# A change to a kernel

A Trainium2 kernel in raw Bass. Each change is traced through the code before it is run; then its result is given, and at the end why.

## The inputs

From the reference program:

~~~python
kernel_name = 'mk_early_fusion_embed_d1_tok_img1024_r4_407cf3'
~~~

The reference program's inputs, by name, type and shape:

~~~text
x: float32 [8, 1, 256, 256]
x_txt: int32 [8, 128]
L0_tok_vector_field: float32 [256, 256, 2]
L0_tok_nabla_w: float32 [2, 1, 3, 3]
L0_tok_div_w: float32 [1, 2, 3, 3]
L0_txt_emb: float32 [8000, 256]
L0_txt_Wq: float32 [4, 256, 256]
L0_txt_Wk: float32 [4, 256, 256]
L0_txt_Wv: float32 [4, 256, 256]
L0_txt_Wc: float32 [4, 256, 256]
L0_txt_W1: float32 [4, 256, 1024]
L0_txt_b1: float32 [4, 1024]
L0_txt_W2: float32 [4, 1024, 256]
L0_txt_b2: float32 [4, 256]
L0_txt_g1: float32 [4, 256]
L0_txt_be1: float32 [4, 256]
L0_txt_g2: float32 [4, 256]
L0_txt_be2: float32 [4, 256]
L0_attn_sink_bias: float32 []
L0_attn_Wq: float32 [256, 256]
L0_attn_bq: float32 [256]
L0_attn_Wk: float32 [64, 256]
L0_attn_bk: float32 [64]
L0_attn_Wv: float32 [64, 256]
L0_attn_bv: float32 [64]
L0_attn_Wo: float32 [256, 256]
L0_attn_bo: float32 [256]
L0_ffn_W_fc: float32 [1024, 256]
L0_ffn_W_proj: float32 [256, 1024]
~~~

## The kernel

This version passes the check below. Parts that the changes do not touch are left out, as marked.

~~~python
from contextlib import ExitStack
import concourse.bass as bass
from concourse import mybir
F32 = mybir.dt.float32
BF16 = mybir.dt.bfloat16
I32 = mybir.dt.int32
U32 = mybir.dt.uint32
ALU = mybir.AluOpType
ACT = mybir.ActivationFunctionType
AX = mybir.AxisListType
P = 128
B, IMG = 8, 256
D, KC = 256, 2
SEQ = 128
VOCAB = 8000
LAYERS, TH, TKD, M = 4, 16, 16, 1024
MC = M // P
TOK = IMG + SEQ
TT = TOK // P
WIN, FH, FKV, HD = 64, 8, 2, 32
EPS = 1e-5
ITERS = 10
PAIRS = B // 2
RPP = IMG // 64
SLOTS = 2 * ITERS
HALF = 8
MASKED = -65536.0
STEPS = 5
SCALE_T = float(TKD) ** -0.5
SCALE_F = float(HD) ** -0.5
ORDER = [("A", 0), ("A", 1), ("F", 0), ("A", 2), ("F", 1), ("A", 3), ("F", 2), ("F", 3)]
def build(nc, d, out):
    with ExitStack() as ctx:
        def sb(name, shape, dt=F32):
            return ctx.enter_context(nc.sbuf_tensor(name, shape, dt))
        def ps(name, shape, dt=F32):
            return ctx.enter_context(nc.psum_tensor(name, shape, dt))
        def sem(name):
            return ctx.enter_context(nc.semaphore(name))
        filtered = nc.dram_tensor("filtered", (2, B, IMG, IMG), F32, kind="Internal").ap()
        ident = sb("ident", [P, P])
# ... lines 42 to 44 left out
        edge = sb("edge", [1, P])
        ones = sb("ones", [P, 4 * P])
        mask = sb("mask", [P, 2, 4, P], BF16)
        head_mask = sb("head_mask", [P, 2])
        pow_half = sb("pow_half", [P, 4])
        row_mask = sb("row_mask", [P, 4])
        bq_m = sb("bq_m", [P, KC, 4])
# ... lines 52 to 63 left out
        w_attn = sb("w_attn", [P, KC, 4 * D])
        w1 = sb("w1", [P, KC, M])
        w2 = sb("w2", [P, MC, D])
        vecs = sb("vecs", [P, 5, D])
        b1 = sb("b1", [P, MC])
        hT = sb("hT", [P, KC, D])
        qm = sb("qm", [P, 2, KC, D])
        kT = sb("kT", [P, KC, D])
        v = sb("v", [P, 2, TH, TKD + 1])
        prob = sb("prob", [P, 2, HALF, P])
        probT = sb("probT", [P, HALF, P])
        neg_max = sb("neg_max", [P, 2, HALF])
        rden = sb("rden", [P, TH])
        attn = sb("attn", [P, 2, D])
        attnT = sb("attnT", [P, KC, D])
        hidT = sb("hidT", [P, MC, D])
        stats = sb("stats", [P, TT, 6])
# ... lines 81 to 101 left out
        bo_f = sb("bo_f", [P, D])
        sink = sb("sink", [P, 1])
        x = sb("x", [P, 2, TT, D])
        xn = sb("xn", [P, TT, D])
        xnT = sb("xnT", [P, KC, WIN + TOK])
        kT_f = sb("kT_f", [P, FKV, WIN + TOK])
        v_f = sb("v_f", [P, 2 * TT, FKV, HD + 1])
        sink_e = sb("sink_e", [P, 2, FH])
        rmax = sb("rmax", [P, 2, FH])
        den = sb("den", [P, FH])
        rden_f = sb("rden_f", [P, FH])
        attn_f = sb("attn_f", [P, TT, D])
        attnT_f = sb("attnT_f", [P, KC, TOK])
        xn2 = sb("xn2", [P, 2, TT, D])
        xn2T = sb("xn2T", [P, KC, TOK])
        hid_f = o_all[:, :, :, :].rearrange("p a r c -> p (a r c)")[:, 0:MC * TOK].rearrange("p (m t) -> p m t", m=MC)
        qz = f3[:, :, :, :].rearrange("p a r c -> p (a r c)")[:, 0:4 * KC * TOK].rearrange("p (r c t) -> p r c t", r=4, c=KC)
        spare = vf[:, :, :, :].rearrange("p a r c -> p (a r c)")
# ... lines 120 to 127 left out
        rows2 = lambda t: t.rearrange("p (r c) -> p r c", r=2)
        hid_flat = hidT[:].rearrange("p m n -> p (m n)")
        gen_vf = [rows2(hid_flat[:, 512 * k:512 * k + 512]) for k in range(2)]
        gen_q, gen_t = rows2(hid_flat[:, 1024:1536]), rows2(hid_flat[:, 1536:2048])
        qm_flat = qm[:].rearrange("p a c n -> p (a c n)")
        gen_g = [rows2(qm_flat[:, 512 * k:512 * k + 512]) for k in range(2)]
        probT_flat = probT[:].rearrange("p h k -> p (h k)")
        gen_o, gen_w = rows2(probT_flat[:, 0:512]), rows2(probT_flat[:, 512:1024])
        halo = ps("halo", [P, 2, IMG])
        ps_s = [ps(f"ps_s{i}", [P, HALF, P]) for i in range(2)]
        ps_t = ps("ps_t", [P, 2, 512])
        ps_m = ps("ps_m", [P, 512])
        s_flat = [t[:, :, :].rearrange("p h k -> p (h k)") for t in ps_s]
        quad = [s_flat[0][:, 0:512], s_flat[0][:, 512:1024], s_flat[1][:, 0:512], s_flat[1][:, 512:1024]]
# ... lines 142 to 144 left out
        names = [
            "l_vec", "l_attn", "l_w1", "l_w2", "l_bc", "l_tok", "l_img", "l_fus", "st_img", "st_out", "g_emb",
            "l_taps",
            "c_pool", "c_scaled", "c_idx", "c_general",
            "pe_hT", "pe_q", "pe_k", "pe_v", "pe_s", "pe_pT", "pe_o", "pe_oT", "pe_wc", "pe_h1T", "pe_ff1", "pe_ff2",
            "act_hT", "act_q", "act_k", "act_v", "act_exp", "act_pT", "act_oT", "act_h1T", "act_ff1",
            "dve_max", "dve_attn", "dve_wc", "dve_ln1", "dve_ff2", "h_ready", "dve_stat", "pool_rstd", "pool_eps",
            "pe_halo", "act_tanh", "act_img", "dve_flux", "dve_div",
            "f_xt", "f_xnT_ps", "f_xnT", "f_q_ps", "f_q", "f_k_ps", "f_k", "f_v_ps", "f_v", "f_s", "f_max", "f_exp", "f_sink",
# ... lines 154 to 159 left out
        s = {n: sem(n) for n in names}
        l_x = [sem(f"l_x{j}") for j in range(2)]
        block = ctx.enter_context(nc.Block())
        def head_of(g, hh):
            return 8 * (hh // 2 % 2) + 2 * (2 * g + hh // 4) + hh % 2
        @block.sync
        def _(sp):
            sp.dma_start(taps[:, 0:18], d["nabla_w"].partition_broadcast(P)).then_inc(s["l_taps"], 16)
# ... lines 168 to 242 left out
        def _(pool):
            c = 0
            def const(ins):
                nonlocal c
                ins.then_inc(s["c_pool"], 1)
                c += 1
                pool.wait_ge(s["c_pool"], c)
            const(pool.memset(ones[:], 1.0))
            const(pool.memset(mask[:], 0.0))
            const(pool.affine_select(out=ident[:], in_=ones[:, 0:P], compare_op=ALU.is_equal, fill=0.0, base=0, pattern=[[-1, P]], channel_multiplier=1))
            const(pool.tensor_copy(ident_h[:], ident[:]))
            const(pool.affine_select(out=up_shift[:], in_=ones[:, 0:P], compare_op=ALU.is_equal, fill=0.0, base=-1, pattern=[[-1, P]], channel_multiplier=1))
            const(pool.affine_select(out=down_shift[:], in_=ones[:, 0:P], compare_op=ALU.is_equal, fill=0.0, base=1, pattern=[[-1, P]], channel_multiplier=1))
            const(pool.memset(up_shift[:, 63:64], 0.0))
            const(pool.memset(down_shift[:, 64:65], 0.0))
            const(pool.memset(edge[:], 0.0))
            const(pool.memset(edge[:, 63:64], -1.0))
            const(pool.memset(edge[:, 127:128], -1.0))
            const(pool.memset(pow_half[:], -0.5))
            const(pool.memset(eps_c[:], EPS))
            for first in range(2):
                for half in range(2):
                    m = mask[64 * half:64 * half + 64, first]
                    const(pool.affine_select(out=m, in_=m, compare_op=ALU.is_gt, fill=MASKED, base=0, pattern=[[0, 4], [1, P]], channel_multiplier=-1))
                    const(pool.affine_select(out=m, in_=m, compare_op=ALU.is_ge, fill=MASKED, base=WIN, pattern=[[0, 4], [-1, P]], channel_multiplier=1))
                    if first and half == 0:
                        const(pool.affine_select(out=m, in_=m, compare_op=ALU.is_ge, fill=MASKED, base=-WIN, pattern=[[0, 4], [1, P]], channel_multiplier=0))
            for t in (v[:, :, :, TKD:], v_f[:, :, :, HD:]):
                const(pool.memset(t, 1.0))
            for t in (xnT[:, :, 0:WIN], kT_f[:, :, 0:WIN], p0[:, :, 0:1]):
                const(pool.memset(t, 0.0))
            const(pool.memset(u[:, :, IMG:], -1.0))
            pool.wait_ge(s["c_idx"], 1)
            for b in range(B):
                pool.indirect_dma_start(h[:, b, :], None, d["emb"], bass.IndirectOffsetOnAxis(ap=tok_idx[:, b:b + 1], axis=0)).then_inc(s["g_emb"], 16)
            with pool.Fori(0, 2 * LAYERS * PAIRS) as n:
                pool.wait_ge(s["dve_stat"], n + 1)
                pool.tensor_tensor(var_eps[:, 0:2], mv[:, 0:2, 1], eps_c[:, 0:2], ALU.add).then_inc(s["pool_eps"], 1)
                pool.wait_ge(s["pool_eps"], n + 1)
                pool.tensor_tensor(rstd[:, 0:2], var_eps[:, 0:2], pow_half[:, 0:2], ALU.pow).then_inc(s["pool_rstd"], 1)
            with pool.Fori(0, 2 * B) as n:
                pool.wait_ge(s["f_stat"], n + 1)
                pool.tensor_tensor(var_eps[:], mv[:, :, 1], eps_c[:, 0:TT], ALU.add).then_inc(s["f_eps"], 1)
                pool.wait_ge(s["f_eps"], n + 1)
                pool.tensor_tensor(rstd[:], var_eps[:], pow_half[:, 0:TT], ALU.pow).then_inc(s["f_rstd"], 1)
        N_CONST = 13 + 9 + 2 + 3 + 1
        @block.tensor
        def _(pe_):
            mm, tr = pe_.matmul, pe_.transpose
            def filter_slot(l, k):
                if k % 2 == 0:
                    pe_.wait_ge(s["act_tanh"], ITERS * l + k // 2 + 1)
                    mm(halo[:, 0], up_shift[:], u[:, 0, 0:IMG], start=True, stop=False)
                    mm(halo[:, 0], edge[:], ones[0:1, 0:IMG], start=False, stop=True).then_inc(s["pe_halo"], 1)
                else:
                    pe_.wait_ge(s["dve_flux"], ITERS * l + k // 2 + 1)
                    mm(halo[:, 1], down_shift[:], p1[:, RPP - 1], start=True, stop=True).then_inc(s["pe_halo"], 1)
            def scores(l, i, n):
                t, g = n // 2, n % 2
                if n == 0:
                    pe_.wait_ge(s["act_q"], 4 * l + i + 1)
                    pe_.wait_ge(s["act_k"], 4 * l + i + 1)
                    pe_.wait_ge(s["act_v"], 4 * l + i + 1)
                for hh in (0, 4, 1, 5, 2, 6, 3, 7):
                    r, c, odd = 32 * (2 * g + hh // 4), hh // 2 % 2, hh % 2
                    last = mm(ps_s[g][:, hh], qm[r:r + 32, odd, c, P * t:P * t + P], kT[r:r + 32, c, P * t:P * t + P], start=True, stop=True)
                last.then_inc(s["pe_s"], 1)
            def turn_probs(l, i, n, done):
                pe_.wait_ge(s["act_exp"], 16 * l + 4 * i + n + 1)
                if n == 0:
                    pe_.wait_ge(s["dve_ff2"], 4 * l + done + 1)
                    pe_.wait_ge(s["dve_wc"], 4 * l + i + 1)
                for hh in range(HALF):
                    last = tr(t_heads[:, hh], prob[:, n % 2, hh], ident[:])
                last.then_inc(s["pe_pT"], 1)
            def attend(l, i, n):
                t, g = n // 2, n % 2
                pe_.wait_ge(s["act_pT"], 16 * l + 4 * i + n + 1)
                if n == 2:
                    pe_.wait_ge(s["dve_attn"], 8 * l + 2 * i + 1)
                for hh in range(HALF):
                    head = head_of(g, hh)
                    last = mm(ps_m[:, 17 * head:17 * head + 17], probT[:, hh], v[:, t, head], start=True, stop=True)
                if g == 1:
                    last.then_inc(s["pe_o"], 1)
            def part_a(l, i, done, slot):
                pe_.wait_ge(s["h_ready"], 4 * l + i + 1)
                pe_.wait_ge(s["l_attn"], 16 * l + 16)
                for t in range(2):
                    for c in range(KC):
                        last = tr(ps_m[:, D * c + P * t:D * c + P * t + P], h[:, 2 * i + t, P * c:P * c + P], ident[:])
                last.then_inc(s["pe_hT"], 1)
                pe_.wait_ge(s["act_hT"], 4 * l + i + 1)
                for w, dst, done_s in ((0, quad[0], s["pe_q"]), (1, quad[1], s["pe_k"])):
                    for m in range(KC):
                        for c in range(KC):
                            last = mm(dst[:, D * m:D * m + D], w_attn[:, c, D * w + P * m:D * w + P * m + P], hT[:, c], start=(c == 0), stop=(c == KC - 1))
                    last.then_inc(done_s, 1)
                for t in range(2):
                    for c in range(KC):
                        last = mm(quad[2][:, D * t:D * t + D], hT[:, c, P * t:P * t + P], w_attn[:, c, 2 * D:3 * D], start=(c == 0), stop=(c == KC - 1))
                last.then_inc(s["pe_v"], 1)
                scores(l, i, 0)
                scores(l, i, 1)
                filter_slot(l, slot)
                turn_probs(l, i, 0, done)
                attend(l, i, 0)
                scores(l, i, 2)
                filter_slot(l, slot + 1)
                turn_probs(l, i, 1, done)
                attend(l, i, 1)
                scores(l, i, 3)
                filter_slot(l, slot + 2)
                turn_probs(l, i, 2, done)
                attend(l, i, 2)
                turn_probs(l, i, 3, done)
                attend(l, i, 3)
                filter_slot(l, slot + 3)
                pe_.wait_ge(s["dve_attn"], 8 * l + 2 * i + 2)
                for t in range(2):
                    for c in range(KC):
                        last = tr(ps_m[:, D * c + P * t:D * c + P * t + P], attn[:, t, P * c:P * c + P], ident[:])
                last.then_inc(s["pe_oT"], 1)
                pe_.wait_ge(s["act_oT"], 4 * l + i + 1)
                for t in range(2):
                    for c in range(KC):
                        last = mm(ps_t[:, 1, D * t:D * t + D], attnT[:, c, P * t:P * t + P], w_attn[:, c, 3 * D:4 * D], start=(c == 0), stop=(c == KC - 1))
                last.then_inc(s["pe_wc"], 1)
            def part_f(l, i, slot):
                pe_.wait_ge(s["dve_ln1"], 4 * l + i + 1)
                for t in range(2):
                    for c in range(KC):
                        last = tr(ps_m[:, D * c + P * t:D * c + P * t + P], h[:, 2 * i + t, P * c:P * c + P], ident[:])
                last.then_inc(s["pe_h1T"], 1)
                pe_.wait_ge(s["act_h1T"], 4 * l + i + 1)
                pe_.wait_ge(s["l_w1"], 16 * l + 16)
                for m in range(MC):
                    for c in range(KC):
                        last = mm(quad[m // 2][:, D * (m % 2):D * (m % 2) + D], w1[:, c, P * m:P * m + P], hT[:, c], start=(c == 0), stop=(c == KC - 1))
                    if m % 2:
                        last.then_inc(s["pe_ff1"], 1)
                pe_.wait_ge(s["l_w2"], 16 * l + 16)
                pe_.wait_ge(s["dve_ff2"], 4 * l + i + 1)
                for t in range(2):
                    for m in range(MC):
                        if t == 0 and m % 2 == 0:
                            pe_.wait_ge(s["act_ff1"], 16 * l + 4 * i + m // 2 + 1)
                        last = mm(ps_t[:, 0, D * t:D * t + D], hidT[:, m, P * t:P * t + P], w2[:, m], start=(m == 0), stop=(m == MC - 1))
                last.then_inc(s["pe_ff2"], 1)
                filter_slot(l, slot)
            pe_.wait_ge(s["c_pool"], N_CONST)
            with pe_.Fori(0, LAYERS) as l:
                slot = done = 0
                for what, i in ORDER:
                    if what == "A":
                        part_a(l, i, done, slot)
                        slot += 4
                    else:
                        part_f(l, i, slot)
                        slot += 1
                        done += 1
            def tile_scores(n, t):
                bank = ps_s[t % 2]
                if t == 2:
                    pe_.wait_ge(s["f_exp"], TT * n + 1)
                m = mask[:, 1 if t == 0 else 0].rearrange("p a k -> p (a k)")
                for hb in range(2):
                    flat = bank[:, 4 * hb:4 * hb + 4].rearrange("p h k -> p (h k)")
                    mm(flat, ident_h[:], m, start=True, stop=False, skip_group_check=True)
                    for hh in range(4 * hb, 4 * hb + 4):
                        r, c = hh % 4, hh // 4
                        for half in range(2):
                            at = P * t + WIN * half
                            last = mm(bank[WIN * half:WIN * half + WIN, hh], qz[:, r, c, at:at + WIN], kT_f[:, c, at:at + P],
                                      start=False, stop=(hh % 4 == 3), skip_group_check=True)
                last.then_inc(s["f_s"], 1)
# ... lines 419 to 504 left out
        def _(act):
            A = act.activation
            pending = []
            def flush():
                while pending:
                    pending.pop(0)()
            def filter_slot(l, k):
                if k % 2 == 0:
                    return
                def later():
                    act.wait_ge(s["dve_div"], ITERS * l + k // 2 + 1)
                    if k < SLOTS - 1:
                        A(u[:, :, 0:IMG], fa, ACT.Tanh).then_inc(s["act_tanh"], 1)
                    else:
                        act.wait_ge(s["st_img"], 16 * l + 16)
                        A(f_out[:], fa, ACT.Copy, scale=2.0).then_inc(s["act_img"], 1)
                pending.append(later)
            def exps(l, i, n):
                act.wait_ge(s["dve_max"], 16 * l + 4 * i + n + 1)
                for hh in range(HALF):
                    last = A(prob[:, n % 2, hh], ps_s[n % 2][:, hh], ACT.Exp, bias=neg_max[:, n % 2, hh:hh + 1])
                last.then_inc(s["act_exp"], 1)
            def probs_out(l, i, n):
                act.wait_ge(s["pe_pT"], 16 * l + 4 * i + n + 1)
                A(probT[:].rearrange("p h k -> p (h k)"), t_flat, ACT.Copy).then_inc(s["act_pT"], 1)
            def part_a(l, i, slot):
                n = 4 * l + i + 1
                act.wait_ge(s["pe_hT"], n)
                A(hT[:].rearrange("p c n -> p (c n)"), ps_m[:], ACT.Copy).then_inc(s["act_hT"], 1)
                act.wait_ge(s["pe_q"], n)
                for odd in range(2):
                    last = A(qm[:, odd].rearrange("p c n -> p (c n)"), quad[0], ACT.Copy, scale=head_mask[:, odd:odd + 1])
                last.then_inc(s["act_q"], 1)
                act.wait_ge(s["pe_k"], n)
                A(kT[:].rearrange("p c n -> p (c n)"), quad[1], ACT.Copy).then_inc(s["act_k"], 1)
                act.wait_ge(s["pe_v"], n)
                for t in range(2):
                    last = A(v[:, t, :, 0:TKD], quad[2][:, D * t:D * t + D].rearrange("p (h k) -> p h k", h=TH), ACT.Copy)
                last.then_inc(s["act_v"], 1)
                flush()
                exps(l, i, 0)
                exps(l, i, 1)
                filter_slot(l, slot)
                probs_out(l, i, 0)
                flush()
                exps(l, i, 2)
                filter_slot(l, slot + 1)
                probs_out(l, i, 1)
                flush()
                exps(l, i, 3)
                filter_slot(l, slot + 2)
                probs_out(l, i, 2)
                probs_out(l, i, 3)
                flush()
                filter_slot(l, slot + 3)
                act.wait_ge(s["pe_oT"], n)
                A(attnT[:].rearrange("p c n -> p (c n)"), ps_m[:], ACT.Copy).then_inc(s["act_oT"], 1)
            def part_f(l, i, slot):
                n = 4 * l + i + 1
                act.wait_ge(s["l_bc"], 16 * l + 16)
                act.wait_ge(s["pe_h1T"], n)
                A(hT[:].rearrange("p c n -> p (c n)"), ps_m[:], ACT.Copy).then_inc(s["act_h1T"], 1)
                for m in range(MC):
                    if m % 2 == 0:
                        act.wait_ge(s["pe_ff1"], 16 * l + 4 * i + m // 2 + 1)
                    last = A(hidT[:, m], quad[m // 2][:, D * (m % 2):D * (m % 2) + D], ACT.Relu, bias=b1[:, m:m + 1])
                    if m % 2:
                        last.then_inc(s["act_ff1"], 1)
                flush()
                filter_slot(l, slot)
            act.wait_ge(s["c_general"], 1)
            with act.If(act.value_load(general[0:1, 0:1], min_val=0, max_val=1) > 0):
                own = gen_u[:, 1:3, 1:IMG + 1]
                def sigmoid(src, count):
                    act.wait_ge(s["gen_u_done"], count)
                    A(own, src, ACT.Tanh).then_inc(s["gen_tanh"], 1)
                    act.wait_ge(s["gen_tanh"], count)
                    A(own, own, ACT.Copy, scale=0.5, bias=0.5).then_inc(s["gen_u_done"], 1)
# ... lines 583 to 590 left out
                act.wait_ge(s["gen_st"], 16 * B)
            act.wait_ge(s["c_pool"], N_CONST)
            act.wait_ge(s["l_img"], 16 * 8)
            act.wait_ge(s["c_scaled"], 3)
            with act.Fori(0, LAYERS) as l:
                A(u[:, :, 0:IMG], o_all[:, bass.ds(l, 1)].rearrange("p a r c -> p (a r) c"), ACT.Tanh).then_inc(s["act_tanh"], 1)
                slot = 0
                for what, i in ORDER:
                    if what == "A":
                        part_a(l, i, slot)
                        slot += 4
                    else:
                        part_f(l, i, slot)
                        slot += 1
                flush()
            def tile_exps(n, t):
                act.wait_ge(s["f_max"], TT * n + t + 1)
                for hh in range(FH):
                    last = A(prob[:, t % 2, hh], ps_s[t % 2][:, hh], ACT.Exp, bias=neg_max[:, t % 2, hh:hh + 1])
                last.then_inc(s["f_exp"], 1)
                A(sink_e[:, t % 2], neg_max[:, t % 2], ACT.Exp, bias=sink[:]).then_inc(s["f_sink"], 1)
# ... lines 612 to 647 left out
        def _(dve):
            chain = [0]
            def tick(ins):
                chain[0] += 1
                ins.then_inc(s["chain"], 1)
                return chain[0]
            def link(ins):
                dve.wait_ge(s["chain"], tick(ins))
            def restart():
                dve.wait_ge(s["chain"], chain[0])
                dve.sem_clear(s["chain"])
                chain[0] = 0
# ... lines 660 to 678 left out
            with dve.If(dve.value_load(general[0:1, 0:1], min_val=0, max_val=1) > 0):
# ... lines 680 to 694 left out
                with dve.Fori(0, B) as b:
# ... lines 696 to 714 left out
                    dve.wait_ge(s["gen_u_done"], (ITERS + 1) * (b + 1) + 1)
                    ts(gen_w, gen_w, 2.0, None, ALU.mult).then_inc(s["gen_out"], 1)
                    dve.wait_ge(s["gen_st"], 16 * b + 16)
                    dve.sem_inc(s["gen_free"], 1)
            dve.wait_ge(s["l_img"], 16 * 8)
            link(ts(vq[:], vf[:], 0.25, None, ALU.mult))
            dve.wait_ge(s["c_pool"], N_CONST)
            for odd in range(2):
                hm = ident[:, :].rearrange("p (g o r) -> p g o r", o=2, r=TKD)[:, :, odd]
                tick(dve.tensor_reduce(head_mask[:, odd:odd + 1], hm, AX.XY, ALU.add))
            for r in range(4):
                tick(dve.tensor_reduce(row_mask[:, r:r + 1], ident[:, 32 * r:32 * r + 32], AX.X, ALU.add))
            dve.wait_ge(s["chain"], chain[0])
            link(ts(row_mask[:], row_mask[:], SCALE_F, None, ALU.mult))
            ts(head_mask[:], head_mask[:], SCALE_T, None, ALU.mult).then_inc(s["c_scaled"], 1)
            dve.wait_ge(s["l_fus"], 16 * 11)
            for m in range(KC):
                ts(bq_m[:, m], row_mask[:], bq_f[:, m:m + 1], None, ALU.mult).then_inc(s["c_scaled"], 1)
            dve.wait_ge(s["g_emb"], 16 * B)
            tt(h[:], h[:], pe[:].unsqueeze(1).to_broadcast([P, B, D]), ALU.add).then_inc(s["h_ready"], 4)
            dve.wait_ge(s["h_ready"], 4)
            def flux(l, k):
# ... lines 737 to 756 left out
            def filter_slot(l, k):
                if k % 2 == 0:
                    flux(l, k)
                else:
                    divergence(l, k)
            def head_max(l, i, n):
                dve.wait_ge(s["pe_s"], 16 * l + 4 * i + n + 1)
                link(dve.tensor_reduce(rmax[:, n % 2], ps_s[n % 2][:], AX.X, ALU.max))
                ts(neg_max[:, n % 2], rmax[:, n % 2], -1.0, None, ALU.mult).then_inc(s["dve_max"], 1)
            def normalise(l, i, t):
                dve.wait_ge(s["pe_o"], 8 * l + 2 * i + t + 1)
                o = ps_m[:, 0:17 * TH].rearrange("p (h k) -> p h k", h=TH)
                link(dve.reciprocal(rden[:].unsqueeze(2), o[:, :, TKD:]))
                tt(attn[:, t].rearrange("p (h k) -> p h k", h=TH), o[:, :, 0:TKD], rden[:].unsqueeze(2).to_broadcast([P, TH, TKD]), ALU.mult).then_inc(s["dve_attn"], 1)
            def moments(src, n, done):
                for t in range(n):
                    tick(dve.bn_stats(stats[:, t], src[:, t]))
                dve.wait_ge(s["chain"], chain[0])
                for t in range(n):
                    last = dve.bn_aggr(mv[:, t], stats[:, t])
                    tick(last) if t < n - 1 else last.then_inc(done, 1)
            def text_residual(n, i, ps_in, add, freed):
                hp = h[:, 2 * i:2 * i + 2]
                wide = lambda r: vecs[:, r].unsqueeze(1).to_broadcast([P, 2, D])
                tt(hp, ps_in.rearrange("p (t n) -> p t n", t=2), hp, ALU.add).then_inc(freed, 1)
                dve.wait_ge(freed, n + 1)
                if add is not None:
                    link(tt(hp, hp, wide(add), ALU.add))
                return hp, wide
            def finish_norm(l, i, order, hp, wide, gain, bias, done):
                moments(hp, 2, s["dve_stat"])
                dve.wait_ge(s["dve_stat"], 8 * l + order)
                dve.wait_ge(s["pool_rstd"], 8 * l + order)
                for t in range(2):
                    tick(ts(hp[:, t], hp[:, t], mv[:, t, 0:1], rstd[:, t:t + 1], ALU.subtract, ALU.mult))
                dve.wait_ge(s["chain"], chain[0])
                link(tt(hp, hp, wide(gain), ALU.mult))
                tt(hp, hp, wide(bias), ALU.add).then_inc(done, 1)
            restart()
            with dve.Fori(0, LAYERS) as l:
                link(dve.memset(q_st, 0.0))
                slot = order = 0
                for what, i in ORDER:
                    n = 4 * l + i + 1
                    order += 1
                    if what == "A":
                        head_max(l, i, 0)
                        head_max(l, i, 1)
                        filter_slot(l, slot)
                        head_max(l, i, 2)
                        filter_slot(l, slot + 1)
                        normalise(l, i, 0)
                        head_max(l, i, 3)
                        filter_slot(l, slot + 2)
                        normalise(l, i, 1)
                        filter_slot(l, slot + 3)
                        slot += 4
                        dve.wait_ge(s["l_vec"], 16 * l + 16)
                        dve.wait_ge(s["pe_wc"], n)
                        hp, wide = text_residual(n, i, ps_t[:, 1], None, s["dve_wc"])
                        finish_norm(l, i, order, hp, wide, 0, 1, s["dve_ln1"])
                    else:
                        filter_slot(l, slot)
                        slot += 1
                        dve.wait_ge(s["pe_ff2"], n)
                        dve.wait_ge(s["dve_ln1"], n)
                        hp, wide = text_residual(n, i, ps_t[:, 0], 2, s["dve_ff2"])
                        finish_norm(l, i, order, hp, wide, 3, 4, s["h_ready"])
                restart()
            def joined_norm(n, src, dst, count, done):
                moments(src, TT, s["f_stat"])
                dve.wait_ge(s["f_stat"], count)
                dve.wait_ge(s["f_rstd"], count)
                for t in range(TT):
                    last = ts(dst[:, t], src[:, t], mv[:, t, 0:1], rstd[:, t:t + 1], ALU.subtract, ALU.mult)
                    tick(last) if t < TT - 1 else last.then_inc(done, 1)
# ... lines 833 to 890 left out
def kernel(**inputs):
# ... lines 892 to 895 left out
    I = {k: np.asarray(v) for k, v in inputs.items()}
# ... lines 897 to 905 left out
    arrays = {
# ... lines 907 to 925 left out
        "bk_f": np.tile(a["bk"].reshape(FKV, HD), (1, 4)).T,
# ... lines 927 to 932 left out
    for name, arr in arrays.items():
        arr = np.ascontiguousarray(arr)
        feeds["in_" + name] = arr
        d[name] = nc.dram_tensor("in_" + name, arr.shape, _mybir.dt.from_np(arr.dtype), kind="ExternalInput").ap()
    out = nc.dram_tensor("out", (B, TOK, D), F32, kind="ExternalOutput").ap()
# ... lines 938 to 941 left out
~~~

## The check

Each version is built for the chip and then run in the instruction-level simulator with its race detector on. The run must end, and the outputs must be finite and agree with the reference within bounds. A version can fail by a data race, a semaphore race, a deadlock, NaN or inf, wrong values, a read of memory that it has not written, or a refusal by the build. The simulator fills memory that was never written with NaN and refuses most reads of bytes that still belong to an earlier tile.

## Change 1, to the kernel above

~~~diff
--- before.py
+++ after.py
@@ -29,6 +29,7 @@
 SCALE_T = float(TKD) ** -0.5
 SCALE_F = float(HD) ** -0.5
 ORDER = [("A", 0), ("A", 1), ("F", 0), ("A", 2), ("F", 1), ("A", 3), ("F", 2), ("F", 3)]
+SLOTS_IN = {"A": 3, "F": 2}
 def build(nc, d, out):
     with ExitStack() as ctx:
         def sb(name, shape, dt=F32):
@@ -45,7 +46,8 @@
         edge = sb("edge", [1, P])
         ones = sb("ones", [P, 4 * P])
         mask = sb("mask", [P, 2, 4, P], BF16)
-        head_mask = sb("head_mask", [P, 2])
+        head_mask = sb("head_mask", [P, HALF])
+        ones_pad = sb("ones_pad", [P, 2, 2 * TKD])
         pow_half = sb("pow_half", [P, 4])
         row_mask = sb("row_mask", [P, 4])
         bq_m = sb("bq_m", [P, KC, 4])
@@ -67,14 +69,14 @@
         vecs = sb("vecs", [P, 5, D])
         b1 = sb("b1", [P, MC])
         hT = sb("hT", [P, KC, D])
-        qm = sb("qm", [P, 2, KC, D])
-        kT = sb("kT", [P, KC, D])
-        v = sb("v", [P, 2, TH, TKD + 1])
+        qT = sb("qT", [P, KC, D])
+        km_all = sb("km", [P, KC * 2 * HALF * P])
+        km = km_all[:].rearrange("p (g t h k) -> p g t h k", g=KC, t=2, h=HALF)
+        v = sb("v", [P, 2, TH, 2 * TKD])
         prob = sb("prob", [P, 2, HALF, P])
         probT = sb("probT", [P, HALF, P])
         neg_max = sb("neg_max", [P, 2, HALF])
-        rden = sb("rden", [P, TH])
-        attn = sb("attn", [P, 2, D])
+        rden = sb("rden", [P, KC, P])
         attnT = sb("attnT", [P, KC, D])
         hidT = sb("hidT", [P, MC, D])
         stats = sb("stats", [P, TT, 6])
@@ -102,7 +104,11 @@
         bo_f = sb("bo_f", [P, D])
         sink = sb("sink", [P, 1])
         x = sb("x", [P, 2, TT, D])
-        xn = sb("xn", [P, TT, D])
+        km_as = lambda k: km_all[:, k * TT * D:(k + 1) * TT * D]
+        xn = km_as(0).rearrange("p (t n) -> p t n", t=TT)
+        attn_f = km_as(1).rearrange("p (t n) -> p t n", t=TT)
+        attnT_f = km_as(2).rearrange("p (c n) -> p c n", c=KC)
+        xn2T = km_as(3).rearrange("p (c n) -> p c n", c=KC)
         xnT = sb("xnT", [P, KC, WIN + TOK])
         kT_f = sb("kT_f", [P, FKV, WIN + TOK])
         v_f = sb("v_f", [P, 2 * TT, FKV, HD + 1])
@@ -110,10 +116,7 @@
         rmax = sb("rmax", [P, 2, FH])
         den = sb("den", [P, FH])
         rden_f = sb("rden_f", [P, FH])
-        attn_f = sb("attn_f", [P, TT, D])
-        attnT_f = sb("attnT_f", [P, KC, TOK])
         xn2 = sb("xn2", [P, 2, TT, D])
-        xn2T = sb("xn2T", [P, KC, TOK])
         hid_f = o_all[:, :, :, :].rearrange("p a r c -> p (a r c)")[:, 0:MC * TOK].rearrange("p (m t) -> p m t", m=MC)
         qz = f3[:, :, :, :].rearrange("p a r c -> p (a r c)")[:, 0:4 * KC * TOK].rearrange("p (r c t) -> p r c t", r=4, c=KC)
         spare = vf[:, :, :, :].rearrange("p a r c -> p (a r c)")
@@ -129,8 +132,7 @@
         hid_flat = hidT[:].rearrange("p m n -> p (m n)")
         gen_vf = [rows2(hid_flat[:, 512 * k:512 * k + 512]) for k in range(2)]
         gen_q, gen_t = rows2(hid_flat[:, 1024:1536]), rows2(hid_flat[:, 1536:2048])
-        qm_flat = qm[:].rearrange("p a c n -> p (a c n)")
-        gen_g = [rows2(qm_flat[:, 512 * k:512 * k + 512]) for k in range(2)]
+        gen_g = [rows2(km_all[:, 512 * k:512 * k + 512]) for k in range(2)]
         probT_flat = probT[:].rearrange("p h k -> p (h k)")
         gen_o, gen_w = rows2(probT_flat[:, 0:512]), rows2(probT_flat[:, 512:1024])
         halo = ps("halo", [P, 2, IMG])
@@ -146,8 +148,8 @@
             "l_vec", "l_attn", "l_w1", "l_w2", "l_bc", "l_tok", "l_img", "l_fus", "st_img", "st_out", "g_emb",
             "l_taps",
             "c_pool", "c_scaled", "c_idx", "c_general",
-            "pe_hT", "pe_q", "pe_k", "pe_v", "pe_s", "pe_pT", "pe_o", "pe_oT", "pe_wc", "pe_h1T", "pe_ff1", "pe_ff2",
-            "act_hT", "act_q", "act_k", "act_v", "act_exp", "act_pT", "act_oT", "act_h1T", "act_ff1",
+            "pe_hT", "pe_q", "pe_k", "pe_v", "pe_s", "pe_pT", "pe_o", "pe_wc", "pe_ff1", "pe_ff2",
+            "act_hT", "act_q", "act_k", "act_v", "act_exp", "act_pT", "act_ff1",
             "dve_max", "dve_attn", "dve_wc", "dve_ln1", "dve_ff2", "h_ready", "dve_stat", "pool_rstd", "pool_eps",
             "pe_halo", "act_tanh", "act_img", "dve_flux", "dve_div",
             "f_xt", "f_xnT_ps", "f_xnT", "f_q_ps", "f_q", "f_k_ps", "f_k", "f_v_ps", "f_v", "f_s", "f_max", "f_exp", "f_sink",
@@ -160,8 +162,6 @@
         s = {n: sem(n) for n in names}
         l_x = [sem(f"l_x{j}") for j in range(2)]
         block = ctx.enter_context(nc.Block())
-        def head_of(g, hh):
-            return 8 * (hh // 2 % 2) + 2 * (2 * g + hh // 4) + hh % 2
         @block.sync
         def _(sp):
             sp.dma_start(taps[:, 0:18], d["nabla_w"].partition_broadcast(P)).then_inc(s["l_taps"], 16)
@@ -267,8 +267,11 @@
                     const(pool.affine_select(out=m, in_=m, compare_op=ALU.is_ge, fill=MASKED, base=WIN, pattern=[[0, 4], [-1, P]], channel_multiplier=1))
                     if first and half == 0:
                         const(pool.affine_select(out=m, in_=m, compare_op=ALU.is_ge, fill=MASKED, base=-WIN, pattern=[[0, 4], [1, P]], channel_multiplier=0))
-            for t in (v[:, :, :, TKD:], v_f[:, :, :, HD:]):
-                const(pool.memset(t, 1.0))
+            const(pool.memset(v_f[:, :, :, HD:], 1.0))
+            const(pool.memset(v[:], 0.0))
+            const(pool.memset(ones_pad[:], 0.0))
+            for o in range(2):
+                const(pool.memset(ones_pad[:, o, TKD * o:TKD * o + TKD], 1.0))
             for t in (xnT[:, :, 0:WIN], kT_f[:, :, 0:WIN], p0[:, :, 0:1]):
                 const(pool.memset(t, 0.0))
             const(pool.memset(u[:, :, IMG:], -1.0))
@@ -285,7 +288,7 @@
                 pool.tensor_tensor(var_eps[:], mv[:, :, 1], eps_c[:, 0:TT], ALU.add).then_inc(s["f_eps"], 1)
                 pool.wait_ge(s["f_eps"], n + 1)
                 pool.tensor_tensor(rstd[:], var_eps[:], pow_half[:, 0:TT], ALU.pow).then_inc(s["f_rstd"], 1)
-        N_CONST = 13 + 9 + 2 + 3 + 1
+        N_CONST = 13 + 9 + 5 + 3 + 1
         @block.tensor
         def _(pe_):
             mm, tr = pe_.matmul, pe_.transpose
@@ -297,15 +300,24 @@
                 else:
                     pe_.wait_ge(s["dve_flux"], ITERS * l + k // 2 + 1)
                     mm(halo[:, 1], down_shift[:], p1[:, RPP - 1], start=True, stop=True).then_inc(s["pe_halo"], 1)
+            def turn_h(l, place, bank):
+                what, i = ORDER[place]
+                pe_.wait_ge(s["h_ready"] if what == "A" else s["dve_ln1"], 4 * l + i + 1)
+                for t in range(2):
+                    for c in range(KC):
+                        last = tr(bank[:, D * c + P * t:D * c + P * t + P], h[:, 2 * i + t, P * c:P * c + P], ident[:])
+                last.then_inc(s["pe_hT"], 1)
             def scores(l, i, n):
                 t, g = n // 2, n % 2
                 if n == 0:
                     pe_.wait_ge(s["act_q"], 4 * l + i + 1)
-                    pe_.wait_ge(s["act_k"], 4 * l + i + 1)
+                if n == 1:
                     pe_.wait_ge(s["act_v"], 4 * l + i + 1)
-                for hh in (0, 4, 1, 5, 2, 6, 3, 7):
-                    r, c, odd = 32 * (2 * g + hh // 4), hh // 2 % 2, hh % 2
-                    last = mm(ps_s[g][:, hh], qm[r:r + 32, odd, c, P * t:P * t + P], kT[r:r + 32, c, P * t:P * t + P], start=True, stop=True)
+                if n < 2:
+                    pe_.wait_ge(s["act_k"], 8 * l + 2 * i + g + 1)
+                for half in range(2):
+                    last = mm(ps_s[g][:, 4 * half:4 * half + 4].rearrange("p h k -> p (h k)"), qT[:, g, P * t:P * t + P],
+                              km[:, g, t, 4 * half:4 * half + 4].rearrange("p h k -> p (h k)"), start=True, stop=True)
                 last.then_inc(s["pe_s"], 1)
             def turn_probs(l, i, n, done):
                 pe_.wait_ge(s["act_exp"], 16 * l + 4 * i + n + 1)
@@ -320,87 +332,88 @@
                 pe_.wait_ge(s["act_pT"], 16 * l + 4 * i + n + 1)
                 if n == 2:
                     pe_.wait_ge(s["dve_attn"], 8 * l + 2 * i + 1)
-                for hh in range(HALF):
-                    head = head_of(g, hh)
-                    last = mm(ps_m[:, 17 * head:17 * head + 17], probT[:, hh], v[:, t, head], start=True, stop=True)
+                for den in range(2):
+                    for o in range(2):
+                        for j in range(4):
+                            hh = 2 * j + o
+                            w = ones_pad[:, o] if den else v[:, t, HALF * g + hh]
+                            last = mm(ps_m[32 * j:32 * j + 32, D * den + P * g:D * den + P * g + P], w, probT[:, hh],
+                                      start=(o == 0), stop=(o == 1), skip_group_check=True)
                 if g == 1:
                     last.then_inc(s["pe_o"], 1)
-            def part_a(l, i, done, slot):
-                pe_.wait_ge(s["h_ready"], 4 * l + i + 1)
-                pe_.wait_ge(s["l_attn"], 16 * l + 16)
+            def project(dst, w, m):
+                for c in range(KC):
+                    last = mm(dst, w_attn[:, c, D * w + P * m:D * w + P * m + P], hT[:, c], start=(c == 0), stop=(c == KC - 1))
+                return last
+            def part_a(l, i, place, done, slot):
+                if i == 0:
+                    pe_.wait_ge(s["l_attn"], 16 * l + 16)
+                pe_.wait_ge(s["act_hT"], 8 * l + place + 1)
+                project(quad[2][:, 0:D], 1, 0).then_inc(s["pe_k"], 1)
+                project(quad[0][:, 0:D], 0, 0)
+                project(quad[0][:, D:2 * D], 0, 1).then_inc(s["pe_q"], 1)
+                filter_slot(l, slot)
+                project(quad[3][:, 0:D], 1, 1).then_inc(s["pe_k"], 1)
                 for t in range(2):
                     for c in range(KC):
-                        last = tr(ps_m[:, D * c + P * t:D * c + P * t + P], h[:, 2 * i + t, P * c:P * c + P], ident[:])
-                last.then_inc(s["pe_hT"], 1)
-                pe_.wait_ge(s["act_hT"], 4 * l + i + 1)
-                for w, dst, done_s in ((0, quad[0], s["pe_q"]), (1, quad[1], s["pe_k"])):
-                    for m in range(KC):
-                        for c in range(KC):
-                            last = mm(dst[:, D * m:D * m + D], w_attn[:, c, D * w + P * m:D * w + P * m + P], hT[:, c], start=(c == 0), stop=(c == KC - 1))
-                    last.then_inc(done_s, 1)
-                for t in range(2):
-                    for c in range(KC):
-                        last = mm(quad[2][:, D * t:D * t + D], hT[:, c, P * t:P * t + P], w_attn[:, c, 2 * D:3 * D], start=(c == 0), stop=(c == KC - 1))
+                        last = mm(quad[1][:, D * t:D * t + D], hT[:, c, P * t:P * t + P], w_attn[:, c, 2 * D:3 * D], start=(c == 0), stop=(c == KC - 1))
                 last.then_inc(s["pe_v"], 1)
+                pe_.wait_ge(s["act_v"], 4 * l + i + 1)
                 scores(l, i, 0)
                 scores(l, i, 1)
-                filter_slot(l, slot)
+                filter_slot(l, slot + 1)
                 turn_probs(l, i, 0, done)
+                scores(l, i, 2)
                 attend(l, i, 0)
-                scores(l, i, 2)
-                filter_slot(l, slot + 1)
                 turn_probs(l, i, 1, done)
+                scores(l, i, 3)
                 attend(l, i, 1)
-                scores(l, i, 3)
+                turn_probs(l, i, 2, done)
                 filter_slot(l, slot + 2)
-                turn_probs(l, i, 2, done)
                 attend(l, i, 2)
                 turn_probs(l, i, 3, done)
+                turn_h(l, place + 1, quad[3])
                 attend(l, i, 3)
-                filter_slot(l, slot + 3)
                 pe_.wait_ge(s["dve_attn"], 8 * l + 2 * i + 2)
-                for t in range(2):
-                    for c in range(KC):
-                        last = tr(ps_m[:, D * c + P * t:D * c + P * t + P], attn[:, t, P * c:P * c + P], ident[:])
-                last.then_inc(s["pe_oT"], 1)
-                pe_.wait_ge(s["act_oT"], 4 * l + i + 1)
                 for t in range(2):
                     for c in range(KC):
                         last = mm(ps_t[:, 1, D * t:D * t + D], attnT[:, c, P * t:P * t + P], w_attn[:, c, 3 * D:4 * D], start=(c == 0), stop=(c == KC - 1))
                 last.then_inc(s["pe_wc"], 1)
-            def part_f(l, i, slot):
-                pe_.wait_ge(s["dve_ln1"], 4 * l + i + 1)
-                for t in range(2):
-                    for c in range(KC):
-                        last = tr(ps_m[:, D * c + P * t:D * c + P * t + P], h[:, 2 * i + t, P * c:P * c + P], ident[:])
-                last.then_inc(s["pe_h1T"], 1)
-                pe_.wait_ge(s["act_h1T"], 4 * l + i + 1)
-                pe_.wait_ge(s["l_w1"], 16 * l + 16)
+            def part_f(l, i, place, slot):
+                pe_.wait_ge(s["act_hT"], 8 * l + place + 1)
+                if i == 0:
+                    pe_.wait_ge(s["l_w1"], 16 * l + 16)
                 for m in range(MC):
+                    if m == 4:
+                        filter_slot(l, slot)
                     for c in range(KC):
                         last = mm(quad[m // 2][:, D * (m % 2):D * (m % 2) + D], w1[:, c, P * m:P * m + P], hT[:, c], start=(c == 0), stop=(c == KC - 1))
                     if m % 2:
                         last.then_inc(s["pe_ff1"], 1)
-                pe_.wait_ge(s["l_w2"], 16 * l + 16)
+                if place + 1 < len(ORDER):
+                    turn_h(l, place + 1, ps_m)
+                if i == 0:
+                    pe_.wait_ge(s["l_w2"], 16 * l + 16)
                 pe_.wait_ge(s["dve_ff2"], 4 * l + i + 1)
                 for t in range(2):
+                    if t:
+                        filter_slot(l, slot + 1)
                     for m in range(MC):
                         if t == 0 and m % 2 == 0:
                             pe_.wait_ge(s["act_ff1"], 16 * l + 4 * i + m // 2 + 1)
                         last = mm(ps_t[:, 0, D * t:D * t + D], hidT[:, m, P * t:P * t + P], w2[:, m], start=(m == 0), stop=(m == MC - 1))
                 last.then_inc(s["pe_ff2"], 1)
-                filter_slot(l, slot)
             pe_.wait_ge(s["c_pool"], N_CONST)
             with pe_.Fori(0, LAYERS) as l:
+                turn_h(l, 0, ps_m)
                 slot = done = 0
-                for what, i in ORDER:
+                for place, (what, i) in enumerate(ORDER):
                     if what == "A":
-                        part_a(l, i, done, slot)
-                        slot += 4
+                        part_a(l, i, place, done, slot)
                     else:
-                        part_f(l, i, slot)
-                        slot += 1
+                        part_f(l, i, place, slot)
                         done += 1
+                    slot += SLOTS_IN[what]
             def tile_scores(n, t):
                 bank = ps_s[t % 2]
                 if t == 2:
@@ -527,51 +540,58 @@
             def probs_out(l, i, n):
                 act.wait_ge(s["pe_pT"], 16 * l + 4 * i + n + 1)
                 A(probT[:].rearrange("p h k -> p (h k)"), t_flat, ACT.Copy).then_inc(s["act_pT"], 1)
-            def part_a(l, i, slot):
+            def h_out(l, place, bank):
+                act.wait_ge(s["pe_hT"], 8 * l + place + 1)
+                A(hT[:].rearrange("p c n -> p (c n)"), bank, ACT.Copy).then_inc(s["act_hT"], 1)
+            def keys_out(l, i, g):
+                act.wait_ge(s["pe_k"], 8 * l + 2 * i + g + 1)
+                for hh in range(HALF):
+                    last = A(km[:, g, :, hh], quad[2 + g][:, 0:D].rearrange("p (t k) -> p t k", t=2), ACT.Copy, scale=head_mask[:, hh:hh + 1])
+                last.then_inc(s["act_k"], 1)
+            def part_a(l, i, place, slot):
                 n = 4 * l + i + 1
-                act.wait_ge(s["pe_hT"], n)
-                A(hT[:].rearrange("p c n -> p (c n)"), ps_m[:], ACT.Copy).then_inc(s["act_hT"], 1)
+                keys_out(l, i, 0)
                 act.wait_ge(s["pe_q"], n)
-                for odd in range(2):
-                    last = A(qm[:, odd].rearrange("p c n -> p (c n)"), quad[0], ACT.Copy, scale=head_mask[:, odd:odd + 1])
-                last.then_inc(s["act_q"], 1)
-                act.wait_ge(s["pe_k"], n)
-                A(kT[:].rearrange("p c n -> p (c n)"), quad[1], ACT.Copy).then_inc(s["act_k"], 1)
+                A(qT[:].rearrange("p c n -> p (c n)"), quad[0], ACT.Copy, scale=SCALE_T).then_inc(s["act_q"], 1)
+                flush()
                 act.wait_ge(s["pe_v"], n)
                 for t in range(2):
-                    last = A(v[:, t, :, 0:TKD], quad[2][:, D * t:D * t + D].rearrange("p (h k) -> p h k", h=TH), ACT.Copy)
+                    src = quad[1][:, D * t:D * t + D].rearrange("p (j o k) -> p j o k", o=2, k=TKD)
+                    dst = v[:, t].rearrange("p (j o) k -> p j o k", o=2)
+                    for o in range(2):
+                        last = A(dst[:, :, o, TKD * o:TKD * o + TKD], src[:, :, o], ACT.Copy)
                 last.then_inc(s["act_v"], 1)
+                keys_out(l, i, 1)
+                filter_slot(l, slot)
                 flush()
                 exps(l, i, 0)
                 exps(l, i, 1)
-                filter_slot(l, slot)
                 probs_out(l, i, 0)
+                filter_slot(l, slot + 1)
                 flush()
                 exps(l, i, 2)
-                filter_slot(l, slot + 1)
                 probs_out(l, i, 1)
-                flush()
                 exps(l, i, 3)
-                filter_slot(l, slot + 2)
                 probs_out(l, i, 2)
                 probs_out(l, i, 3)
+                h_out(l, place + 1, quad[3])
+                filter_slot(l, slot + 2)
                 flush()
-                filter_slot(l, slot + 3)
-                act.wait_ge(s["pe_oT"], n)
-                A(attnT[:].rearrange("p c n -> p (c n)"), ps_m[:], ACT.Copy).then_inc(s["act_oT"], 1)
-            def part_f(l, i, slot):
-                n = 4 * l + i + 1
+            def part_f(l, i, place, slot):
                 act.wait_ge(s["l_bc"], 16 * l + 16)
-                act.wait_ge(s["pe_h1T"], n)
-                A(hT[:].rearrange("p c n -> p (c n)"), ps_m[:], ACT.Copy).then_inc(s["act_h1T"], 1)
                 for m in range(MC):
+                    if m == 4:
+                        flush()
                     if m % 2 == 0:
                         act.wait_ge(s["pe_ff1"], 16 * l + 4 * i + m // 2 + 1)
                     last = A(hidT[:, m], quad[m // 2][:, D * (m % 2):D * (m % 2) + D], ACT.Relu, bias=b1[:, m:m + 1])
                     if m % 2:
                         last.then_inc(s["act_ff1"], 1)
+                filter_slot(l, slot)
                 flush()
-                filter_slot(l, slot)
+                if place + 1 < len(ORDER):
+                    h_out(l, place + 1, ps_m[:])
+                filter_slot(l, slot + 1)
             act.wait_ge(s["c_general"], 1)
             with act.If(act.value_load(general[0:1, 0:1], min_val=0, max_val=1) > 0):
                 own = gen_u[:, 1:3, 1:IMG + 1]
@@ -594,14 +614,11 @@
             act.wait_ge(s["c_scaled"], 3)
             with act.Fori(0, LAYERS) as l:
                 A(u[:, :, 0:IMG], o_all[:, bass.ds(l, 1)].rearrange("p a r c -> p (a r) c"), ACT.Tanh).then_inc(s["act_tanh"], 1)
+                h_out(l, 0, ps_m[:])
                 slot = 0
-                for what, i in ORDER:
-                    if what == "A":
-                        part_a(l, i, slot)
-                        slot += 4
-                    else:
-                        part_f(l, i, slot)
-                        slot += 1
+                for place, (what, i) in enumerate(ORDER):
+                    (part_a if what == "A" else part_f)(l, i, place, slot)
+                    slot += SLOTS_IN[what]
                 flush()
             def tile_exps(n, t):
                 act.wait_ge(s["f_max"], TT * n + t + 1)
@@ -719,14 +736,13 @@
             dve.wait_ge(s["l_img"], 16 * 8)
             link(ts(vq[:], vf[:], 0.25, None, ALU.mult))
             dve.wait_ge(s["c_pool"], N_CONST)
-            for odd in range(2):
-                hm = ident[:, :].rearrange("p (g o r) -> p g o r", o=2, r=TKD)[:, :, odd]
-                tick(dve.tensor_reduce(head_mask[:, odd:odd + 1], hm, AX.XY, ALU.add))
+            for hh in range(HALF):
+                tick(dve.tensor_reduce(head_mask[:, hh:hh + 1], ident[:, TKD * hh:TKD * hh + TKD], AX.X, ALU.add))
             for r in range(4):
                 tick(dve.tensor_reduce(row_mask[:, r:r + 1], ident[:, 32 * r:32 * r + 32], AX.X, ALU.add))
             dve.wait_ge(s["chain"], chain[0])
-            link(ts(row_mask[:], row_mask[:], SCALE_F, None, ALU.mult))
-            ts(head_mask[:], head_mask[:], SCALE_T, None, ALU.mult).then_inc(s["c_scaled"], 1)
+            ts(row_mask[:], row_mask[:], SCALE_F, None, ALU.mult).then_inc(s["c_scaled"], 1)
+            dve.wait_ge(s["c_scaled"], 1)
             dve.wait_ge(s["l_fus"], 16 * 11)
             for m in range(KC):
                 ts(bq_m[:, m], row_mask[:], bq_f[:, m:m + 1], None, ALU.mult).then_inc(s["c_scaled"], 1)
@@ -765,9 +781,9 @@
                 ts(neg_max[:, n % 2], rmax[:, n % 2], -1.0, None, ALU.mult).then_inc(s["dve_max"], 1)
             def normalise(l, i, t):
                 dve.wait_ge(s["pe_o"], 8 * l + 2 * i + t + 1)
-                o = ps_m[:, 0:17 * TH].rearrange("p (h k) -> p h k", h=TH)
-                link(dve.reciprocal(rden[:].unsqueeze(2), o[:, :, TKD:]))
-                tt(attn[:, t].rearrange("p (h k) -> p h k", h=TH), o[:, :, 0:TKD], rden[:].unsqueeze(2).to_broadcast([P, TH, TKD]), ALU.mult).then_inc(s["dve_attn"], 1)
+                nums, dens = (ps_m[:, D * k:D * k + D].rearrange("p (c n) -> p c n", c=KC) for k in range(2))
+                link(dve.reciprocal(rden[:], dens))
+                tt(attnT[:, :, P * t:P * t + P], nums, rden[:], ALU.mult).then_inc(s["dve_attn"], 1)
             def moments(src, n, done):
                 for t in range(n):
                     tick(dve.bn_stats(stats[:, t], src[:, t]))
@@ -800,28 +816,27 @@
                     n = 4 * l + i + 1
                     order += 1
                     if what == "A":
+                        filter_slot(l, slot)
                         head_max(l, i, 0)
                         head_max(l, i, 1)
-                        filter_slot(l, slot)
+                        filter_slot(l, slot + 1)
                         head_max(l, i, 2)
-                        filter_slot(l, slot + 1)
+                        head_max(l, i, 3)
                         normalise(l, i, 0)
-                        head_max(l, i, 3)
                         filter_slot(l, slot + 2)
                         normalise(l, i, 1)
-                        filter_slot(l, slot + 3)
-                        slot += 4
                         dve.wait_ge(s["l_vec"], 16 * l + 16)
                         dve.wait_ge(s["pe_wc"], n)
                         hp, wide = text_residual(n, i, ps_t[:, 1], None, s["dve_wc"])
                         finish_norm(l, i, order, hp, wide, 0, 1, s["dve_ln1"])
                     else:
                         filter_slot(l, slot)
-                        slot += 1
+                        filter_slot(l, slot + 1)
                         dve.wait_ge(s["pe_ff2"], n)
                         dve.wait_ge(s["dve_ln1"], n)
                         hp, wide = text_residual(n, i, ps_t[:, 0], 2, s["dve_ff2"])
                         finish_norm(l, i, order, hp, wide, 3, 4, s["h_ready"])
+                    slot += SLOTS_IN[what]
                 restart()
             def joined_norm(n, src, dst, count, done):
                 moments(src, TT, s["f_stat"])
~~~

### Trace

1. Diff in order.
- `SLOTS_IN` replaces the slot counts 4/1 with 3/2.
- SBUF: `head_mask` widened, `ones_pad` added, `qm`/`kT` become `qT`/`km`, `v` is padded to 32 columns, `rden` is resized, `attn` removed. `xn`, `attn_f`, `attnT_f`, `xn2T` and `gen_g` become views of `km_all`.
- Semaphores `pe_oT`, `pe_h1T`, `act_oT`, `act_h1T` are removed, and `head_of` with them.
- Pool: memsets, `N_CONST`.
- PE: `turn_h`, new `scores`, `attend`, `project`, `part_a`, `part_f`.
- ACT: `h_out`, `keys_out`, reordered flushes.
- DVE: masks, `c_scaled`, `normalise` into `attnT`, reordered slots.

2. Space and views. Added floats per partition: 512 + 4096 + 1024 + 256 + 8 + 64 = 5960. Removed: 1024 + 512 + 544 + 16 + 512 + 4·768 + 2 = 5682. Growth is about 1.1 KB, and the total cannot be formed. `km_all` holds 2·2·8·128 = 4096 floats, and the four views end at 3072, disjoint. `gen_g` ends at 1024.

3. Constants. `v_f`, `v`, `ones_pad` and two ones blocks make 5, and `N_CONST` says 5. `c_scaled` gets 1 from `row_mask` and 2 from `bq_m`, which is the 3 ACT waits for. `head_mask` is covered by the chain wait before the first of these.

4. Head layout. `head_mask[:, hh]` sums ident columns 16hh..16hh+15, so it is one on those partitions. `km[:, g, t, hh]` is K of block g with only head 8g+hh. `scores` contracts 128 partitions with `qT[:, g]`, N = 4·128 = 512, one bank. `SCALE_T` is applied once, on `qT`. The values match.

5. `attend`. Is the output legal? M=32 at partition 32j, columns `D*den + P*g`, K=128. Partitions 0/32/64/96 are valid column tiles, and one row tile is used throughout. Even heads fill v columns 0:16, odd heads 16:32, the rest is zero from Pool. The two matmuls o=0,1 add to rows 32j..32j+31, which are features 16hh of block g.

6. Does `start` at j=1 wipe j=0 before o=1 adds? The Trainium skill's PSUM page gives the zero region as bank × written 32-partition quadrants, so each j clears only its own quadrant. For den=1 the bits clear again, but the den=0 data is complete and stays. The same holds for g=1. DVE then reads numerators at 0:256 and denominators at 256:512, both [P,2,128]. The multiply has one PSUM input, and `link` orders `rden`. Denominators cover all 128 rows through `ones_pad`.

7. PSUM reuse in `part_a`. quad[2] takes K0, quad[0] Q, quad[3] K1, quad[1] V. `scores` 0 overwrites quads 0 and 1 after `act_q` and the explicit `act_v` wait. `scores` 1 overwrites quads 2 and 3 after `act_k` 8l+2i+2, which follows both `keys_out` calls. `scores` 2 and 3 follow `act_exp` 0 and 1. `turn_h` into quad[3] follows `turn_probs` 3, which waited for `act_exp` 3, itself behind `dve_max` 3. The next part waits for `act_hT` before any write to quads.

8. ps_m. `turn_h` in F writes it: the preceding A waited for `dve_attn` +2. The next A's `attend` follows `act_hT`. At the layer turn, place 6's use was released by `act_hT` 8l+8. `attend` 2 waits for `dve_attn` +1. No open overlap.

9. ps_t. `turn_probs` 1 comes after `attend` 0, which waits for `act_pT`; 2 and 3 likewise. `pe_wc` follows `attend` 3, ff2 follows `dve_ff2`. DVE on bank 1 and PE on bank 0 are different banks.

10. SBUF reuse. `probs_out(n+1)` writes `probT` after `pe_pT` n+1, issued after `attend(n)`; matmuls complete in program order, so this holds. `exps` 2 rewrites `prob[0]` after `pe_pT` 0. `hT` is rewritten after `pe_hT`, behind all its readers. `km`, `qT`, `v` are rewritten after pe_k/pe_q/pe_v of the next part, behind earlier scores and attends. `attnT` is rewritten after the next `pe_o`, behind the wc matmuls.

11. Counts. `pe_hT`: place 0 plus seven next-place turns = 8 per layer, matching 8l+place+1. `pe_k`, `act_k`: 2 per pair, 8 per layer. Slots: 4·3 + 4·2 = 20. `h_ready` for A i in layer l: 4 + 4(l-1) + i + 1 = 4l+i+1. Removed `act_oT`/`act_h1T` waits are replaced by `dve_attn` and `act_hT`.

12. Deadlock in slots? A0: 0-2, A1: 3-5, F0: 6,7, A2: 8-10, F1: 11,12, A3: 13-15, F2: 16,17, F3: 18,19.
- A0: PE 1 follows scores 1, DVE 1 follows max 1, ACT tanh follows `probs_out` 0, PE 2 follows turn 2. DVE 2 follows normalise 0, whose `attend` 1 precedes it. `exps` 3 needs max 3, issued before normalise 0.
- A1: ACT flushes slot 3 after `keys_out` 1; PE 4 is behind scores 1, which needs only that. Slot 5 is flushed after `h_out`; `turn_h` needs `dve_ln1` of A0, already done.
- F0 leaves slot 7 pending. In A2, ACT flushes it after Q; PE slot 8 comes after `pe_q`, so ACT can reach the flush.
- F1: slot 11 is flushed after all ReLUs; PE 12 sits before t=1, whose t=0 needs only ReLUs.
- F2 leaves 17; F3 flushes at m == 4, with PE slot 18 after the first four outputs. Slot 19 is flushed at layer end.

13. Would `turn_h` inside F2 for F3 hang on `dve_ln1` 4l+4? DVE ends A3 before F2's slots, and needs only A3's `pe_wc`. No cycle.

14. Aliases in fusion: ACT's last `km` write and PE's last `km` read precede the final `pe_ff2`, which DVE awaits before `xn`. ACT and PE finish their layer loops first. The fusion bodies, `divergence`, `flux` and most of the DMA waits are left out, so their use of the aliases and of removed names is not visible.

15. Weighing: no fault found. The riskiest new access is the quadrant-wise accumulation in ps_m, closed by `start=(o == 0)` on separate 32-partition quadrants; next is the quad[3] transpose, closed by `act_exp` 3. The forecast is a pass, with residual risk in unseen lines.

Verdict before the run: it passes the check (chance of passing: 85 in 100).

### Result

The version passed the check.

## Why change 1 passed

A near version deadlocked:

~~~text
DeadlockException: Deadlock detected!
simulate(): machine quiescent with 52 timeline(s) still parked — deadlock:
  core 0 I-2136: parked on SemWait { wait: SyncWait { sync_type: semaphore, id: 119, ant_name: Some("pe_v"), wait_mode: sem_ge_reg, wait_value: None, wait_reg: Some("Activation_tmp_2131") }, receive_overhead_ns: 8 }
  core 0 I-3084: parked on SemWait { wait: SyncWait { sync_type: semaphore, id: 142, ant_name: Some("pe_halo"), wait_mode: sem_ge_reg, wait_value: None, wait_reg: Some("DVE_tmp_3081") }, receive_overhead_ns: 7 }
[cut]
~~~

From that version to this one:

~~~diff
--- before.py
+++ after.py
@@ -554,4 +554,5 @@
                 act.wait_ge(s["pe_q"], n)
                 A(qT[:].rearrange("p c n -> p (c n)"), quad[0], ACT.Copy, scale=SCALE_T).then_inc(s["act_q"], 1)
+                flush()
                 act.wait_ge(s["pe_v"], n)
                 for t in range(2):
~~~

The easiest place to break is A2, which has slots 8 to 10. F0 ends with slot 7 still in `pending`, because its last `filter_slot(l, slot + 1)` has no `flush()` behind it. That closure issues the tanh that PE needs. Initial tanh plus slots 1, 3, 5 and 7 make 10l+5, the value PE's slot 8 waits for on `act_tanh` (8//2+1 = 5).

In `part_a` PE runs `filter_slot(l, slot)` after `pe_q` and before the second key block and the values, hence before `pe_v`. ACT runs `flush()` after the `act_q` copy and before `act.wait_ge(s["pe_v"], n)`, so the tanh can be issued.

The near version lacks only that `flush()`. ACT waits for `pe_v`, PE likely waits for `act_tanh`, and the closure that would raise it sits behind ACT's wait. The message shows the Activation wait on `pe_v` and a DVE wait on `pe_halo`, consistent with PE's missing halo. The PE entry and the part are not in the printed lines, so A2 is likely. The deciding rule comes from the code: each engine's waits block what follows on its queue. The same cycle would hang a chip (not run).

The trace in hindsight. The forecast was right. Step 12 decided it: "In A2, ACT flushes it after Q; PE slot 8 comes after `pe_q`". Step 15 ranked other accesses as riskiest, though the near run shows this flush is essential.

False: step 12, F1, "whose t=0 needs only ReLUs". That group also waits for `dve_ff2` at 4l+2, met by F0's residual. Step 13, "needs only A3's `pe_wc`": DVE also waits for `l_vec` and, in `finish_norm`, `pool_rstd`. Neither closes a cycle.

Step 14 rested on left-out lines for the aliases in the fusion bodies; the pass settles that doubt for the simulator alone.

To carry over. When work is deferred on one engine and another engine's wait for it is moved ahead of a result the first engine awaits, check each part boundary for an entry still pending, and that its flush comes before that await.
